# A change to a kernel

A Trainium2 kernel in raw Bass. Each change is traced through the code before it is run; then its result is given, and at the end why.

## The inputs

The reference program's inputs, by name, type and shape:

~~~text
x: float32 [4, 512, 256]
ctx_1024: float32 [4, 512, 256]
L0_ffn_kernel: bfloat16 [256, 256]
L0_ffn_input_scale: float32 [1]
L0_ffn_kernel_scale: float32 [1]
L0_ffn_bias: bfloat16 [256]
L1_xattn_Wq: float32 [256, 256]
L1_xattn_Wkv: float32 [512, 256]
L1_xattn_Wproj: float32 [256, 256]
L1_xattn_bproj: float32 [256]
L1_ffn_router_weight: float32 [8, 256]
L1_ffn_router_bias: float32 [8]
L1_ffn_gate_up_proj: float32 [8, 1024, 256]
L1_ffn_gate_up_proj_bias: float32 [8, 1024]
L1_ffn_down_proj: float32 [8, 256, 512]
L1_ffn_down_proj_bias: float32 [8, 256]
~~~

## The kernel

This version passes the check below. Parts that the changes do not touch are left out, as marked.

~~~python
from contextlib import ExitStack
import concourse.bass as bass
import math
import numpy as np
from concourse import mybir
F32, F16, BF16, I32 = mybir.dt.float32, mybir.dt.float16, mybir.dt.bfloat16, mybir.dt.int32
ALU, ACT, AX = mybir.AluOpType, mybir.ActivationFunctionType, mybir.AxisListType
P = 128
B, S, D = 4, 512, 256
H, HD = 16, 16
T = S // P
KD = D // P
NT = B * T
E, I = 8, 512
# ... lines 15 to 17 left out
HH = H // 2
# ... lines 19 to 24 stand in the diff
KR = 3 * HD
# ... lines 26 to 31 left out
EB = 4
# ... lines 33 to 38 left out
XW = D + E
GU, DN = KD * 2 * I, IT * D
WSTEP = 1024
WP = (GU + DN) // WSTEP
EARLY_E = 6
# ... lines 44 to 47 left out
HI = B * S // P
FIRST = NT - T
# ... lines 50 to 52 left out
def need(eng, sem, value):
    if not (isinstance(value, int) and value <= 0):
        eng.wait_ge(sem, value)
# ... lines 56 to 99 left out
    out["before"] = np.tile((np.arange(E)[None, :] < np.arange(E)[:, None]).astype(np.float32)[None], (P, 1, 1))
    out["route_consts"] = np.concatenate([out.pop(name).reshape(P, -1) for name, _ in ROUTE_CONSTS], axis=1)
    return out
def route_parts(consts, table=ROUTE_CONSTS):
    parts, at = {}, 0
    for name, shape in table:
        n = math.prod(shape)
        part = consts[:, at:at + n]
# ... lines 108 to 114 stand in the diff
    at = [n_no // 2]
    def room(n):
        at[0] += n
        return raw[:, at[0] - n:at[0]]
    by_tile = lambda a: a.rearrange("p (e t) -> p e t", e=E)
    parts["high_token"] = room(HI * E * FIRST // 2).bitcast(F16).rearrange("p (h x) -> p h x", h=HI)
# ... lines 121 to 127 stand in the diff
    square = lambda a: a.rearrange("p t (i j) -> p t i j", i=E)
# ... lines 129 to 137 left out
def weigh_experts(dve, done, tmp, chosen, combine):
    expo, total = tmp[4], tmp[3]
    done(dve.tensor_tensor(expo[:], expo[:], chosen.rearrange("p e t -> p t e"), ALU.mult))
    done(dve.tensor_reduce(total[:], expo[:], AX.X, ALU.add))
    done(dve.reciprocal(total[:], total[:]))
    done(dve.tensor_tensor(expo[:], expo[:], total[:, :, None].to_broadcast([P, T, E]), ALU.mult))
    done(dve.tensor_scalar(combine, expo[:], 1 / (WS * WS), None, ALU.mult))
class Experts:
    pass
def expert_stage(keep, sem, gu_ps, misc, sc, w, raw_next):
    m = Experts()
    m.gu_ps, m.dn_ps, m.tr_ps, m.w, m.raw_next = gu_ps, misc, sc, w, raw_next
# ... lines 150 to 154 left out
    m.h16 = [h[:, i] for i in range(2)]
    m.prod, m.y_raw = m.prod_room[:, 0:2], m.prod_room[:, 2:4].rearrange("p i (r d) -> p i r d", r=2)
    m.low_hot = m.low_room[:].rearrange("p i s -> p (i s)").bitcast(F16).rearrange("p (e l t) -> p e l t", e=E, l=P)
# ... lines 158 to 160 left out
    tails = [w[i][:, EARLY_E:, :].rearrange("p e c -> p (e c)").bitcast(F32) for i in range(2)]
    m.gx_early = tails[0][:, 0:EB * 2 * XW].rearrange("p (i r c) -> p i r c", i=EB, r=2)
    at = [0]
    def room(*shape):
        n = math.prod(shape)
        at[0] += n
        part = tails[1][:, at[0] - n:at[0]]
        if len(shape) == 1:
# ... lines 169 to 174 stand in the diff
    m.step_of, m.base_left, m.twice_no = room(E), room(E), room(NP)
    m.g_in = [sem(f"g_in{i}") for i in range(GX)]
    m.list_ok, m.share_of_ok, m.share_ok = sem("list_ok"), sem("share_of_ok"), sem("share_ok")
    m.bias_of_ok, m.bias_put = sem("bias_of_ok"), sem("bias_put")
    m.x_tr, m.xt_ok = sem("x_tr"), sem("xt_ok")
    m.gate_mm, m.up_mm = sem("gate_mm"), sem("up_mm")
    m.glu_ok, m.up_ok, m.up_cut, m.prod_ok = sem("glu_ok"), sem("up_ok"), sem("up_cut"), sem("prod_ok")
    m.h_hi, m.h_lo = sem("h_hi"), sem("h_lo")
# ... lines 183 to 186 left out
def parts(i):
# ... lines 188 to 190 left out
def gathered(m, i):
    return m.gx_early[:, i] if i < EB else m.gx[:, i % GX]
def turned(m, i):
# ... lines 194 to 201 stand in the diff
                                in_offset=bass.IndirectOffsetOnAxis(ap=m.block_rows[:, i, r:r + 1], axis=0),
                                bounds_check=n - 1).then_inc(m.g_in[i % GX], 16)
def take_turned(act, m, i):
    act.wait_ge(m.x_tr, i + 1)
# ... lines 206 to 214 left out
        ins = act.activation(m.glu[:, half, cols], m.gu_ps[:, 2 * half, cols], ACT.Gelu_apprx_sigmoid,
                             bias=m.bias_now[:, i % 4, r, it:it + 1], scale=1 / WS)
    ins.then_inc(m.glu_ok, 1)
def take_up(act, m, n):
    i, half = n // 2, n % 2
    act.wait_ge(m.up_mm, n + 1)
    for q, r, cols in parts(i):
        it = 2 * half + q
# ... lines 223 to 232 stand in the diff
    need(dve, m.bias_put, i)
    n = 2 if single(i) else 1
    dve.tensor_tensor(bias_of[:, 0:n], bias16[:].rearrange("p e j -> p j e")[:, None].to_broadcast([P, n, 8, E]),
                      own[:, 0:n, None, :].to_broadcast([P, n, 8, E]), ALU.mult).then_inc(m.bias_of_ok, 1)
    dve.wait_ge(m.bias_of_ok, i + 1)
    dve.tensor_reduce(m.bias_now[:, i % 4, 0:n, :], bias_of[:, 0:n], AX.X, ALU.add).then_inc(m.bias_put, 1)
def put_prod(dve, m, n):
    dve.wait_ge(m.up_ok, n + 1)
    dve.tensor_scalar(m.up[:, n % 2, :], m.up[:, n % 2, :], WS * (1 - LIMIT), WS * (1 + LIMIT), ALU.max, ALU.min).then_inc(m.up_cut, 1)
    dve.wait_ge(m.up_cut, n + 1)
    dve.wait_ge(m.glu_ok, n + 1)
    need(dve, m.h_hi, n - 1)
    dve.scalar_tensor_tensor(m.prod[:, n % 2, :], m.glu[:, n % 2, :], GLU_LIMIT, m.up[:, n % 2, :],
                             ALU.min, ALU.mult).then_inc(m.prod_ok, 1)
def put_low(dve, m, n):
    dve.wait_ge(m.h_hi, n + 1)
    dve.tensor_tensor(m.h16[1][:, n % 4].rearrange("p i r -> p (i r)"), m.prod[:, n % 2, :],
                      m.h16[0][:, n % 4].rearrange("p i r -> p (i r)"), ALU.subtract).then_inc(m.h_lo, 1)
# ... lines 251 to 253 left out
        _, values = nc.values_load_multi_w_load_instructions(
            m.early_table[0:1, k, s:s + n], engines=(engine,), min_val=0, max_val=hi,
            skip_runtime_bounds_check_because="counted over the first experts, at most their number")
# ... lines 257 to 263 left out
def turn_rows(pe, m, ident16, i):
    pe.wait_ge(m.g_in[i % GX], (i // GX + 1) * 32)
# ... lines 266 to 272 left out
def gate_or_up(pe, m, n, g):
    i, half = n // 2, n % 2
    pe.wait_ge(m.xt_ok, i + 1)
    need(pe, (m.glu_ok, m.up_ok)[g], n - 1)
    for q, r, cols in parts(i):
        own = slice(cols.start - q * ROWS, cols.stop - q * ROWS)
        for kd in range(KD):
            col = kd * 2 * I + g * I + (2 * half + q) * P
            for j, (wi, xi) in enumerate(WX):
                ins = pe.matmul(m.gu_ps[:, 2 * half + g, cols], weights(m, i, r, wi, slice(col, col + P)),
                                m.xt[:, i % 2, kd, xi, own], start=(j == 0 and kd == 0), stop=(j == 2 and kd == KD - 1))
    ins.then_inc((m.gate_mm, m.up_mm)[g], 1)
def xattn_ffn_moe_kernel(nc, t, out):
# ... lines 286 to 291 left out
    with ExitStack() as both:
        def keep(name, shape, dt=F32):
            return both.enter_context(nc.sbuf_tensor(name, shape, dt))
        def sem(name):
            return both.enter_context(nc.semaphore(name))
        raw = keep("raw", [P, GU + DN])
        bias16, logit, ident16 = keep("bias16", [P, E, 8]), keep("logit", [P, NT, E]), keep("ident16", [P, P], F16)
        chosen, combine = keep("chosen", [P, E, NT + 1], F16), keep("combine", [P, NT, E])
# ... lines 300 to 302 left out
        tmp = above, equal, keep("rank", [P, T, E]), keep("top", [P, T]), keep("expo", [P, T, E])
# ... lines 304 to 307 left out
        raw_next = keep("raw_next", [P, GU + DN])
        misc, sc, gu_ps = (both.enter_context(nc.psum_tensor(name, [P, n, 512], F32)) for name, n in (("misc", 2), ("sc", 2), ("gu_ps", 4)))
# ... lines 310 to 328 left out
def load_expert(sp, t, raw, w_in, e):
    gu = t["gate_up_t"].rearrange("e (k p) j -> e p k j", k=KD)[e]
    sp.dma_start(raw[:, 0:GU].rearrange("p (k j) -> p k j", k=KD), gu).then_inc(w_in, 16)
    dn = t["down_t"].rearrange("e (k p) d -> e p k d", k=IT)[e]
    sp.dma_start(raw[:, GU:].rearrange("p (k d) -> p k d", k=IT), dn).then_inc(w_in, 16)
def phase_a(nc, t, out, stack0_d, stack1_d, max_d, x_d, xr_d, raw, raw_next, w, bias16, routing, ident16, prep, m):
    with ExitStack() as ctx:
        def sb(name, shape, dt=F32):
            return ctx.enter_context(nc.sbuf_tensor(name, shape, dt))
        def sem(name):
            return ctx.enter_context(nc.semaphore(name))
# ... lines 340 to 343 left out
        x_b, xq_t, y_a, y_b, x3, t1 = (prep[n] for n in ("x_b", "xq_t", "y_a", "y_b", "x3", "t1"))
# ... lines 345 to 351 stand in the diff
        half_power = sb("half_power", [P, T])
# ... lines 353 to 373 left out
        x4 = x_an[:].rearrange("p t d -> p (t d)").bitcast(F16).rearrange("p (u k h n) -> p u k h n", u=2, k=KD, h=2)
        misc, sc, st, pv = m.dn_ps, m.tr_ps, m.gu_ps[:, 0:2, :], m.gu_ps[:, 2:4, :]
# ... lines 376 to 418 left out
        den_mm, den_rec, den_spread, den_turn = (sem(f"den_{n}") for n in ("mm", "rec", "spread", "turn"))
        o_norm = sem("o_norm")
        x_bias = sem("x_bias")
        pr_mm, pr_x = sem("pr_mm"), sem("pr_x")
        row_hi, row_lo = sem("row_hi"), sem("row_lo")
        tr4, t4_ok = sem("tr4"), sem("t4_ok")
        rt_mm, rt_ok = sem("rt_mm"), sem("rt_ok")
        w_in, w_hi, w_lo = [sem(f"w_in{i}") for i in range(2)], sem("w_hi"), sem("w_lo")
        x_out = sem("x_out")
        chosen_zero, zero_ok = sem("chosen_zero"), sem("zero_ok")
        list_in, list_pre, list_step, list_low, list_mm, list_took = (sem(f"list_{n}") for n in ("in", "pre", "step", "low", "mm", "took"))
        choose_step, rt_exp, weigh_step, share_out = sem("choose_step"), sem("rt_exp"), sem("weigh_step"), sem("share_out")
        flat = lambda ap: ap.rearrange("p t d -> p (t d)")
        heads = lambda ap: ap[:].rearrange("p c (h d) -> p c h d", d=HD)
        LAST = B - 1
# ... lines 434 to 438 left out
        ARGS = {}
        ARGS |= {name: TURN0 for name in ("turn0", "turn0_high", "turn0_low", "turn0_store")}
        ARGS |= {name: halves for name in ("normalise_a", "o_part", "o_rest", "root_a", "rows_high", "rows_low", "stats_a",
                                        "copy_q", "linear", "linear_add", "linear_scale", "o_add", "o_proj",
                                        "stack0", "state", "state_low", "state_sum", "turn3", "turn3_take", "turn4",
                                        "turn4_take", "turn_q", "v", "v_take")}
        ARGS |= {name: range(4) for name in ("qk", "qk_high", "qk_low", "qk_store")}
        ARGS |= {name: quads for name in ("den", "den_rec", "den_spread", "den_turn", "max_copy", "max_split",
                                        "max_store", "max_turn", "o_norm", "o_take", "stack1")}
# ... lines 448 to 454 stand in the diff
        ARGS |= {name: range(SLOTS) for name in ("exp", "score")}
        ARGS |= {name: pieces for name in ("w_high", "w_low")}
        ARGS |= {name: chunks for name in ("r_mask", "r_scores")}
        ARGS |= {name: tiles for name in ("max_reduce", "maxima")}
# ... lines 459 to 479 left out
        def bank(name, arg, i=0):
            pair, n = bank_no[name, arg]
            return (misc if pair == "misc" else sc)[:, (n + i) % 2, :]
# ... lines 483 to 642 left out
        def _(pool):
# ... lines 644 to 681 left out
            def early_gather(b, i):
# ... lines 683 to 688 left out
        def _(act):
# ... lines 690 to 730 left out
            def r_take_(b, arg):
# ... lines 732 to 735 left out
                act.activation(o_r[:, n % 2, :], bank("r_outs", arg), ACT.Copy).then_inc(r_take, 1)
# ... lines 737 to 742 left out
            def turn3_take(b, k):
                act.wait_ge(tr3, b * 2 + k + 1)
                need(act, qk_mm, b * 4)
                act.activation(x3[:, k, :], bank("turn3", k), ACT.Copy).then_inc(t3_ok, 1)
            def qk_high(b, n):
                act.wait_ge(qk_mm, b * 4 + n + 1)
                need(act, st1_out[n % 2], (b * 4 + 2 * (n // 2)) * 16)
                act.activation(t1[0][:, n % 2, :], bank("qk", n), ACT.Copy).then_inc(qk_hi, 1)
# ... lines 751 to 756 left out
            def exp(b, slot):
                n = b * SLOTS + slot
                for i in range(2):
# ... lines 760 to 762 left out
                    act.activation(p32[n // 2 % RING][:, 2 * (n % 2) + i, :], st[:, i, :], ACT.Exp, scale=QSCALE).then_inc(s_exp, 1)
            def o_take_(b, q):
                act.wait_ge(pv_mm, b * SLOTS // 2 + 4 * (q + 1))
# ... lines 766 to 771 stand in the diff
            def w_high(_, arg):
# ... lines 773 to 776 left out
                act.activation(w[0][:, e, cols], (raw, raw_next)[e % 2][:, cols], ACT.Copy, scale=WS).then_inc(w_hi, 1)
            def route_exp(b, _):
                act.wait_ge(choose_step, (b + 1) * CHOOSE_STEPS)
                act.activation(tmp[4][:], tmp[4][:], ACT.Exp).then_inc(rt_exp, 1)
            run({"route_exp": route_exp, "normalise": normalise, "normalise_a": normalise_a, "turn0_high": turn0_high, "state_low": state_low, "r_take": r_take_,
# ... lines 782 to 788 stand in the diff
                count = [0]
                def done(ins):
                    count[0] += 1
                    ins.then_inc(sem_, 1)
                    dve.wait_ge(sem_, count[0])
# ... lines 794 to 806 left out
            def quantise_weights(b, _):
# ... lines 808 to 811 left out
                done, count = steps(w8_step)
# ... lines 813 to 899 left out
            def quantise(b, i):
                count = [(0, 3, 5)[i]]
# ... lines 902 to 957 left out
            def den_rec_(b, q):
# ... lines 959 to 961 left out
                dve.reciprocal(rden[:], (sc[:, 0, :] if last_quad(b, q) else bank("den", q))[:, 0:T * 4]).then_inc(den_rec, 1)
            def o_norm_(b, q):
                dve.wait_ge(den_turn, b * QUADS + q + 1)
                need(dve, pr_mm, b * 2)
                dve.tensor_tensor(o_t[:, q, :], sc[:, 0, :] if last_quad(b, q) else bank("den_turn", q), o_raw[:, q % 2, :], ALU.mult).then_inc(o_norm, 1)
            def x_bias_(b, _):
                dve.wait_ge(x_back, (b + 1) * 16)
                dve.tensor_tensor(x_a[:], x_a[:], biasp[:, None, :].to_broadcast([P, T, D]), ALU.add).then_inc(x_bias, 1)
            def o_add(b, u):
                dve.wait_ge(x_bias, b + 1)
                dve.wait_ge(pr_mm, b * 2 + u + 1)
                xs = x_a[:, 2 * u:2 * u + 2, :].rearrange("p t d -> p (t d)")
                dve.tensor_tensor(xs, bank("o_part" if b == LAST else "o_proj", u), xs, ALU.add).then_inc(pr_x, 1)
# ... lines 975 to 989 left out
            def rows_low(b, u):
# ... lines 991 to 996 stand in the diff
                                         1 / WS, bias_r[:, None, :].to_broadcast([P, T, E]), ALU.mult, ALU.add).then_inc(rt_ok, 1)
            def w_low(_, arg):
                e, i = arg
                dve.wait_ge(w_hi, e * WP + i + 1)
                cols = slice(i * WSTEP, (i + 1) * WSTEP)
                dve.scalar_tensor_tensor(w[1][:, e, cols], (raw, raw_next)[e % 2][:, cols], WS, w[0][:, e, cols],
                                         ALU.mult, ALU.subtract).then_inc(w_lo, 1)
            def counted(sem_, at):
                count = [at]
                def done(ins):
                    count[0] += 1
                    ins.then_inc(sem_, 1)
                    dve.wait_ge(sem_, count[0])
                return done, count
            def list_place(b, _):
                done, _ = counted(list_step, 0)
                pre = sc[:, 1, 0:E * (FIRST + 1)].rearrange("p (e t) -> p e t", e=E)
                dve.wait_ge(list_pre, 1)
# ... lines 1015 to 1021 left out
            def list_high(b, _):
                done, _ = counted(list_step, 6)
                over = lambda a: a[:, None, :].to_broadcast([P, HI, E * FIRST])
                dve.wait_ge(list_in, 16)
                done(dve.tensor_tensor(lists["high_token"], lists["high_no"], over(lists["high16"].rearrange("p e t -> p (e t)")), ALU.is_equal))
# ... lines 1027 to 1033 stand in the diff
                dve.wait_ge(list_mm, last)
                dve.tensor_copy(lists["rows_first"][:, first * HI:last * HI], sc[:, 1, 256 + first * HI:256 + last * HI]).then_inc(list_took, 1)
            def list_early(b, _):
                done, count = counted(list_step, 8)
# ... lines 1038 to 1065 left out
            def early_rows(b, i):
                if i == 0:
                    dve.wait_ge(list_took, 1)
# ... lines 1069 to 1073 left out
            def choose(b, _):
# ... lines 1075 to 1077 left out
                done, count = counted(choose_step, b * CHOOSE_STEPS)
                tiles_ = slice(b * T, (b + 1) * T)
                choose_experts(dve, done, logit[:, tiles_, :], route_const["before"], tmp, chosen[:, :, tiles_])
                assert count[0] == (b + 1) * CHOOSE_STEPS
            def weigh(b, _):
                dve.wait_ge(rt_exp, b + 1)
                done, count = counted(weigh_step, b * WEIGH_STEPS)
                tiles_ = slice(b * T, (b + 1) * T)
                weigh_experts(dve, done, tmp, chosen[:, :, tiles_], combine[:, tiles_, :])
                assert count[0] == (b + 1) * WEIGH_STEPS
# ... lines 1088 to 1094 stand in the diff
                 "quantise": quantise, "copy_q": copy_q, "linear_add": linear_add,
                 "qk_low": qk_low, "max_reduce": max_reduce, "max_split": max_split, "max_copy": max_copy,
                 "den_rec": den_rec_, "o_norm": o_norm_, "x_bias": x_bias_, "o_add": o_add,
                 "stats_a": stats_a, "rows_low": rows_low, "route_take": route_take, "w_low": w_low})
        @block.tensor
        def _(pe):
# ... lines 1101 to 1312 left out
            def o_part(b, u):
# ... lines 1314 to 1316 left out
            def o_rest(b, u):
                pe.wait_ge(o_norm, (b + 1) * QUADS)
                project(bank("o_part", u), u, (QUADS - 1,)).then_inc(pr_mm, 1)
            def turn4(b, u):
# ... lines 1321 to 1329 left out
                ins.then_inc(tr4, 1)
            def route(b, _):
# ... lines 1332 to 1334 left out
                pe.wait_ge(t4_ok, (b + 1) * 2)
# ... lines 1336 to 1340 left out
                ins.then_inc(rt_mm, 1)
            def list_pre_(b, _):
                pe.wait_ge(m_cp, B * QUADS)
                pe.wait_ge(list_in, 16)
                pe.wait_ge(choose_step, LAST * CHOOSE_STEPS)
                pre = sc[:, 1, 0:E * (FIRST + 1)].rearrange("p (e t) -> p e t", e=E)
                pe.matmul(pre, lists["lower"], chosen[:, :, 0:FIRST + 1], start=True, stop=False, skip_group_check=True)
                for i in range(FIRST):
                    ins = pe.matmul(pre[:, :, i + 1:], lists["ones"], chosen[:, :, i:i + 1].to_broadcast([P, E, FIRST - i]),
                                    start=False, stop=(i == FIRST - 1), skip_group_check=True)
                ins.then_inc(list_pre, 1)
# ... lines 1352 to 1358 stand in the diff
                if i == 0:
                    pe.wait_ge(list_took, 2)
# ... lines 1361 to 1364 left out
            def early_gate(b, arg):
# ... lines 1366 to 1371 stand in the diff
                        m.pe_regs["early", s] = m.pe_regs[1, s]
# ... lines 1373 to 1387 left out
CHOOSE_STEPS, WEIGH_STEPS = 7, 5
EARLY_STEP = 8 + 11
def phase_m(nc, t, out, xr_d, w, raw, raw_next, bias16, routing, ident16, m):
    with ExitStack() as ctx:
        def sb(name, shape, dt=F32):
            return ctx.enter_context(nc.sbuf_tensor(name, shape, dt))
        def sem(name):
            return ctx.enter_context(nc.semaphore(name))
        SPARE = E * HI
        GROUPS = ((0, 1), (1, E))
# ... lines 1398 to 1404 stand in the diff
        high16, low16 = (sb(name, [P, E, T], F16) for name in ("high16", "low16"))
        low_hot = m.low_hot
# ... lines 1407 to 1411 left out
        half_hot, half_by = (sb(name, [P, HALF_SLOTS, E]) for name in ("half_hot", "half_by"))
# ... lines 1413 to 1424 stand in the diff
        late_in, late_hi, late_lo = sem("late_in"), sem("late_hi"), sem("late_lo")
        m.dn_mm, y_add, y_ok = sem("dn_mm"), sem("y_add"), sem("y_ok")
        y_out = sem("y_out")
        flat = lambda a: a[:].rearrange("p a b -> p (a b)")
# ... lines 1429 to 1432 left out
        def _(sp):
# ... lines 1434 to 1440 stand in the diff
                load_expert(sp, t, raw_next, late_in, e)
        @block.scalar
        def _(act):
            def unit(n):
                take_gate(act, m, n)
                take_up(act, m, n)
            def late_high(n):
                e, i = LATE_PIECES[n]
                if n == 0:
                    act.wait_ge(m.x_tr, EB)
                    act.wait_ge(m.share_ok, EB)
                act.wait_ge(late_in, (e - EARLY_E + 1) * 2 * 16)
                cols = slice(i * WSTEP, (i + 1) * WSTEP)
                act.activation(w[0][:, e, cols], raw_next[:, cols], ACT.Copy, scale=WS).then_inc(late_hi, 1)
            def scale_y(i):
                act.wait_ge(y_add, i + 1)
                act.wait_ge(m.share_ok, i + 1)
                need(act, y_out, 32 * (i - 1))
                for r in range(2):
                    if i == NB - 1 and r == 1:
                        act.wait_ge(y_add, i + 2)
# ... lines 1462 to 1469 stand in the diff
            take_high(act, m, 4)
            unit(5)
            take_high(act, m, 5)
# ... lines 1473 to 1488 left out
        def _(pool):
# ... lines 1490 to 1493 left out
            def add_rows(i):
# ... lines 1495 to 1497 left out
                if single(i):
                    if i + GX + 1 < NB:
                        gather_rows(pool, m, xr_d, i + GX + 1)
                    pool.wait_ge(y_out, 32 * i + 16)
# ... lines 1502 to 1512 stand in the diff
                if not single(i) and i + GX + 1 < NB:
                    gather_rows(pool, m, xr_d, i + GX + 1)
# ... lines 1515 to 1517 left out
        def _(dve):
            count = [0]
            def done(ins):
                count[0] += 1
                ins.then_inc(rt, 1)
# ... lines 1523 to 1533 stand in the diff
            done(dve.tensor_scalar(high16[:], high[:], ROUND, None, ALU.subtract))
# ... lines 1535 to 1543 stand in the diff
                dve.tensor_tensor(low_hot[:, e], lists["low_no"][:, :, 0:T], low16[:, e, None, :].to_broadcast([P, P, T]),
                                  ALU.is_equal).then_inc(low_ok, 1)
            def take_rows(g):
# ... lines 1547 to 1549 left out
                dve.tensor_tensor(rows[:, at], tr_ps[:, 1, 256 + first * HI:256 + last * HI], lists["rows_first"][:, at], ALU.add).then_inc(rows_ok, 1)
# ... lines 1551 to 1577 left out
                done(dve.tensor_tensor(more[:], const["before"], odd[:, None, :].to_broadcast([P, E, E]), ALU.mult))
# ... lines 1579 to 1621 left out
            def list_rows(i):
# ... lines 1623 to 1636 left out
            def take_share(i):
# ... lines 1638 to 1641 left out
                dve.tensor_reduce(share[:, i, :], share_of[:], AX.X, ALU.add).then_inc(m.share_ok, 1)
# ... lines 1643 to 1648 left out
            def collect(i):
                if i == 0:
                    dve.wait_ge(bias_in, 16)
                down = lambda r: dn_ps[:, down_bank(i, r), r * D:(r + 1) * D]
                if i < EB:
                    load_early(nc, m, m.dve_regs, 1, 2 * i // 4 * 4, EARLY_E - 1, mybir.EngineType.DVE)
                    at = [bass.ds(m.dve_regs[1, 2 * i + r], 1) for r in range(2)]
                elif i in HALF_OF:
                    at = [bass.ds(look_up_half(1, HALF_OF[i] + r, E - 1), 1) for r in range(2)]
                else:
                    at = [slice(0, 1) if i == EB else bass.ds(look_up(1, PAIR_OF[i], E - 1), 1)] * 2
                dve.wait_ge(m.dn_mm, i + 1)
                need(dve, y_ok, i - 1)
                if single(i) or i == NB - 1:
                    for r in range(2):
                        if i == NB - 1 and r == 1:
                            dve.wait_ge(m.dn_mm, i + 2)
                        ins = dve.scalar_tensor_tensor(y_raw[:, i % 2, r, :], bias_d[:, at[r], :].rearrange("p o d -> p (o d)"), WS * WS,
                                                       down(r), ALU.mult, ALU.add)
                        if i == NB - 1 or r == 1:
                            ins.then_inc(y_add, 1)
                else:
# ... lines 1671 to 1682 stand in the diff
            lay_table()
            take_rows(1)
            list_rows(EB + 1)
# ... lines 1686 to 1716 left out
        def _(pe):
# ... lines 1718 to 1741 left out
            def gate_up(i, half):
                if half == 0 and PAIR_OF.get(i) in FIRST_BLOCK:
                    pe.wait_ge(late_lo, (FIRST_BLOCK.index(PAIR_OF[i]) + 1) * WP)
                if half == 0 and i == MIXED[0]:
                    pe.wait_ge(late_lo, len(LATE_PIECES))
                gate_or_up(pe, m, 2 * i + half, 0)
                gate_or_up(pe, m, 2 * i + half, 1)
            def down(i):
                need(pe, y_add, i - 1)
                for its, rs in [(range(IT), (0, 1))] if i < NB - 1 else [(range(IT), (0,)), (range(IT), (1,))]:
                    if i == NB - 1 and rs == (1,):
                        pe.wait_ge(y_add, i)
                    for it in its:
                        if it % 2 == 0 and rs[0] == 0:
                            pe.wait_ge(m.h_lo, 2 * i + it // 2 + 1)
                        for j, (wi, hi) in enumerate(WX):
                            for r in rs:
                                ins = pe.matmul(dn_ps[:, down_bank(i, r), r * D:(r + 1) * D],
                                                h16[hi][:, (2 * i + it // 2) % 4, it % 2, r * P:(r + 1) * P],
                                                weights(m, i, r, wi, slice(GU + it * D, GU + (it + 1) * D)),
                                                start=(it == 0 and j == 0 and r == rs[0]), stop=(it == IT - 1 and j == 2),
                                                skip_group_check=True)
                    ins.then_inc(m.dn_mm, 1)
            def list_expert(e):
                pe.wait_ge(low_ok, e + 1)
                if e == 1:
                    pe.wait_ge(rows_ok, 1)
                for tile in range(T):
# ... lines 1770 to 1776 stand in the diff
            for i in range(T):
# ... lines 1778 to 1788 stand in the diff
            for i in range(2, NB):
# ... lines 1790 to 1802 left out
CHOSEN_STEP = 5
# ... lines 1804 to 1835 stand in the diff
     "next_ctx": ((76,), (200,), (462,)),
# ... lines 1837 to 1888 left out
     "max_split": ((204, 265, 321, 392), (483, 557, 624, 714), (797, 866, 925, 987), (1049, 1106, 1178, 1240)),
# ... lines 1890 to 1901 stand in the diff
     "state": ((5, 17), (86, 101), (227, 316), (504, 563)),
# ... lines 1903 to 1926 left out
     "values": ((224, 241, 253, 260, 300, 326, 332, 358, 379, 400, 421, 434, 463, 474, 480, 490), (521, 529, 539, 553,
        601, 615, 644, 651, 677, 695, 705, 742, 766, 788, 803, 805), (837, 845, 855, 869, 900, 913, 935, 949, 970,
# ... lines 1929 to 1935 stand in the diff
}
# ... lines 1937 to 1939 left out
def kernel(**inputs):
# ... lines 1941 to 1943 left out
    flat = a["ctx_1024"].reshape(B * S, D)
# ... lines 1945 to 1965 left out
~~~

## The check

Each version is built for the chip and then run in the instruction-level simulator with its race detector on. The run must end, and the outputs must be finite and agree with the reference within bounds. A version can fail by a data race, a semaphore race, a deadlock, NaN or inf, wrong values, a read of memory that it has not written, or a refusal by the build. The simulator fills memory that was never written with NaN and refuses most reads of bytes that still belong to an earlier tile.

## Change 1, to the kernel above

~~~diff
--- before.py
+++ after.py
@@ -19,6 +19,7 @@
 QUADS = H // 4
 RING = 3
 GX = 4
+LOW_HOT = 4
 WX = ((0, 0), (0, 1), (1, 0))
 RM = 6
 ROW = 64
@@ -108,7 +109,7 @@
         parts[name] = part if len(shape) == 1 else part.rearrange("p (a b) -> p a b", a=shape[0])
         at += n
     return parts
-def list_parts(raw, raw_next):
+def list_parts(raw):
     n_no = sum(math.prod(shape) for _, shape in LIST_NO)
     parts = dict(numbers=raw[:, 0:n_no // 2].bitcast(F16))
     parts |= route_parts(parts["numbers"], LIST_NO)
@@ -121,7 +122,6 @@
     parts["rows_first"] = room(E * HI)
     parts["place"], parts["high"], parts["unchosen"] = (by_tile(room(E * FIRST)) for _ in range(3))
     parts["high16"], parts["low16"] = (by_tile(room(E * FIRST // 2).bitcast(F16)) for _ in range(2))
-    parts["low_hot"] = raw_next[:].bitcast(F16).rearrange("p (n l t) -> p n l t", l=P, t=FIRST)
     return parts
 def choose_experts(dve, done, logit, before, tmp, chosen):
     above, equal, rank, top, expo = tmp
@@ -169,6 +169,9 @@
             return part
         names = " ".join("abcd"[:len(shape)])
         return part.rearrange(f"p ({names}) -> p {names}", **{x: k for x, k in zip("abcd", shape)})
+    one_hot = lambda a: a.bitcast(F16).rearrange("p (l t) -> p l t", l=P)
+    n_gx, n_hot = EB * 2 * XW, P * FIRST // 2
+    m.low_first = [one_hot(tails[0][:, n_gx:n_gx + n_hot])] + [one_hot(room(n_hot)) for _ in range(LOW_HOT - 1)]
     m.early_of, m.early_hot = room(2, 8, E), room(2 * EB, E)
     m.whole, m.whole_n, m.whole_sum, m.whole_ends = room(EARLY_E, FIRST), room(EARLY_E), room(EARLY_E, EARLY_E), room(EARLY_E)
     m.past, m.spent, m.first, m.expert = room(2 * EB, EARLY_E), room(2 * EB, EARLY_E), room(2 * EB), room(2 * EB)
@@ -194,8 +197,9 @@
     return m.tr_ps[:, 1 if i < 2 else 0 if i <= EB else i % 2, :].bitcast(F16)
 def gather_rows(pool, m, xr_d, i):
     pool.wait_ge(m.list_ok, i + 1)
-    need(pool, m.x_tr, i - GX + 1)
-    need(pool, m.share_ok, i - GX + 1)
+    if i >= EB + GX:
+        pool.wait_ge(m.x_tr, i - GX + 1)
+        pool.wait_ge(m.share_ok, i - GX + 1)
     n = (B - 1) * S if i < EB else B * S
     for r in range(2):
         pool.indirect_dma_start(out=gathered(m, i)[:, r, :], out_offset=None, in_=xr_d[0:n],
@@ -223,10 +227,14 @@
         ins = act.activation(m.up[:, half, cols], m.gu_ps[:, 2 * half + 1, cols], ACT.Identity,
                              bias=m.bias_now[:, i % 4, r, 4 + it:5 + it])
     ins.then_inc(m.up_ok, 1)
+def take_high_early(pool, m, n):
+    pool.wait_ge(m.prod_ok, n + 1)
+    pool.tensor_copy(m.h16[0][:, n % 4].rearrange("p i r -> p (i r)"), m.prod[:, n % 2, :]).then_inc(m.h_hi, 1)
 def take_high(act, m, n):
+    if n == 4:
+        act.wait_ge(m.h_hi, n)
     act.wait_ge(m.prod_ok, n + 1)
-    if n >= 4:
-        need(act, m.dn_mm, n // 2 - 1)
+    need(act, m.dn_mm, n // 2 - 1)
     act.activation(m.h16[0][:, n % 4].rearrange("p i r -> p (i r)"), m.prod[:, n % 2, :], ACT.Copy).then_inc(m.h_hi, 1)
 def put_bias(dve, m, bias16, bias_of, own, i):
     need(dve, m.up_ok, 2 * (i - 3))
@@ -345,7 +353,7 @@
         x_q = x_b
         logit, chosen, combine, consts, tmp, base, zero16 = routing
         route_const = route_parts(consts)
-        lists = list_parts(raw, raw_next)
+        lists = list_parts(raw)
         ctx_n = ctx_pad[:, 0:T * D].rearrange("p (t d) -> p t d", t=T)
         chunk_decay, causal, ident = prep["chunk_decay"], prep["causal"], sb("ident", [P, P])
         ident_bf = prep["ident_bf"]
@@ -448,7 +456,7 @@
         ARGS |= {name: range(E) for name in ("w_load", "list_low", "list_rows")}
         ARGS |= {name: range(2) for name in ("list_take", "early_take")}
         ARGS |= {name: range(3) for name in ("early_turn",)}
-        ARGS |= {name: range(EB) for name in ("early_rows", "early_bias", "early_gather", "early_up", "early_glu", "early_high", "early_prod", "early_low")}
+        ARGS |= {name: range(EB) for name in ("early_rows", "early_bias", "early_gather", "early_up", "early_glu")}
         ARGS |= {name: [(n, g) for n in range(4) for g in range(2)] for name in ("early_gate",)}
         ARGS |= {name: range(3) for name in ("normalise", "quantise", "root", "stats")}
         ARGS |= {name: twos for name in ("r_add", "r_back", "r_outs", "r_take")}
@@ -766,6 +774,8 @@
                 need(act, o_norm, b * QUADS + q - 1)
                 act.activation(o_raw[:, q % 2, :], pv[:, q % 2, :], ACT.Copy).then_inc(o_take, 1)
             def turn4_take(b, u):
+                if b == LAST:
+                    return
                 act.wait_ge(tr4, b * 2 + u + 1)
                 need(act, rt_mm, b)
                 act.activation(x4[:, u].rearrange("p k h n -> p (k h n)"), bank("turn4", u).bitcast(F16), ACT.Copy).then_inc(t4_ok, 1)
@@ -782,7 +792,7 @@
                  "linear_scale": linear_scale, "turn3_take": turn3_take, "qk_high": qk_high, "v_take": v_take, "exp": exp, "o_take": o_take_,
                  "rows_high": rows_high, "turn4_take": turn4_take, "w_high": w_high,
                  "early_take": lambda b, i: take_turned(act, m, i), "early_glu": lambda b, n: take_gate(act, m, n),
-                 "early_up": lambda b, n: take_up(act, m, n), "early_high": lambda b, n: take_high(act, m, n)})
+                 "early_up": lambda b, n: take_up(act, m, n)})
         @block.vector
         def _(dve):
             def steps(sem_):
@@ -991,6 +1001,12 @@
                 two = slice(2 * u, 2 * u + 2)
                 dve.wait_ge(row_hi, b * 2 + u + 1)
                 dve.tensor_tensor(x_rows[:, two, 1, :], x_an[:, two, :], x_rows[:, two, 0, :], ALU.subtract).then_inc(row_lo, 1)
+            def turn4_copy(b, u):
+                if b < LAST:
+                    return
+                dve.wait_ge(tr4, b * 2 + u + 1)
+                need(dve, rt_mm, b)
+                dve.tensor_copy(x4[:, u].rearrange("p k h n -> p (k h n)"), bank("turn4", u).bitcast(F16)).then_inc(t4_ok, 1)
             def route_take(b, _):
                 dve.wait_ge(rt_mm, b + 1)
                 dve.scalar_tensor_tensor(logit[:, b * T:(b + 1) * T, :], bank("route", 0)[:, 0:T * E].rearrange("p (t e) -> p t e", t=T),
@@ -1027,7 +1043,7 @@
                 done(dve.tensor_tensor(lists["high_token"], lists["high_token"], over(lists["token"]), ALU.mult))
             def list_low_(b, e):
                 need(dve, list_mm, e - LOW_HOT + 1)
-                dve.tensor_tensor(lists["low_hot"][:, e % LOW_HOT], lists["low_no"],
+                dve.tensor_tensor(m.low_first[e % LOW_HOT], lists["low_no"],
                                   lists["low16"][:, e, None, :].to_broadcast([P, P, FIRST]), ALU.is_equal).then_inc(list_low, 1)
             def list_take(b, part):
                 first, last = ((0, EARLY_E), (EARLY_E, E))[part]
@@ -1088,7 +1104,7 @@
             run({"list_place": list_place, "list_high": list_high, "list_low": list_low_, "list_take": list_take,
                  "list_early": list_early, "list_used": list_used, "early_rows": early_rows,
                  "early_bias": lambda b, i: put_bias(dve, m, bias16, m.early_of, m.early_hot[:, 2 * i:2 * i + 2, :], i),
-                 "early_prod": lambda b, n: put_prod(dve, m, n), "early_low": lambda b, n: put_low(dve, m, n),
+                 "turn4_take": turn4_copy,
                  "quantise_weights": quantise_weights, "choose": choose, "weigh": weigh,
                  "stats": stats, "normalise": normalise, "rotate": rotate, "turn0_low": turn0_low,
                  "state_sum": state_sum, "state_low": state_low, "r_mask": r_mask_, "r_add": r_add_,
@@ -1352,7 +1368,7 @@
             def list_rows(b, e):
                 pe.wait_ge(list_low, e + 1)
                 for i in range(FIRST):
-                    ins = pe.matmul(sc[:, 1, 256 + e * HI:256 + (e + 1) * HI], lists["low_hot"][:, e % LOW_HOT, :, i],
+                    ins = pe.matmul(sc[:, 1, 256 + e * HI:256 + (e + 1) * HI], m.low_first[e % LOW_HOT][:, :, i],
                                     lists["high_token"][:, :, e * FIRST + i], start=(i == 0), stop=(i == FIRST - 1))
                 ins.then_inc(list_mm, 1)
             def early_turn(b, i):
@@ -1366,6 +1382,7 @@
                 n, g = arg
                 if (n, g) == (0, 0):
                     pe.wait_ge(list_step, EARLY_STEP)
+                    pe.wait_ge(w_lo, EARLY_E * WP)
                     for s in (0, 4):
                         load_early(nc, m, m.pe_regs, 1, s, EARLY_E - 1, mybir.EngineType.PE)
                     for s in range(2 * EB):
@@ -1398,7 +1415,7 @@
         LAST = slice((B - 1) * T, B * T)
         logit, chosen, combine, consts, tmp, base, zero16 = routing
         const = route_parts(consts)
-        lists = list_parts(raw, raw_next)
+        lists = list_parts(raw)
         high_hot, high_token = (sb(name, [P, HI, E * T], F16) for name in ("high_hot", "high_token"))
         bias_d, counts, steps = sb("bias_d", [P, E, D]), sb("counts", [P, E]), sb("steps", [P, E])
         unchosen, place, high = (sb(name, [P, E, T]) for name in ("unchosen", "place", "high"))
@@ -1413,12 +1430,12 @@
         half_base, half_add = (sb(name, [P, 2, HALF_SLOTS]) for name in ("half_base", "half_add"))
         rows = sb("rows", [P, SPARE + 2 * E], I32)
         block_rows, share, share_of = m.block_rows, m.share, m.share_of
-        bias_of, euler = sb("bias_of", [P, 2, 8, E]), sb("euler", [P, T * E])
+        bias_of = sb("bias_of", [P, 2, 8, E])
         m.gx = sb("gx", [P, GX, 2, XW])
         y_raw, y = m.y_raw, sb("y", [P, 2, 2, D])
         h16, dn_ps, tr_ps = m.h16, m.dn_ps, m.tr_ps
         bias_in, share_out = sem("bias_in"), sem("m_share_out")
-        euler_ok, rt, rt_exp = sem("euler_ok"), sem("rt"), sem("m_rt_exp")
+        rt, rt_exp = sem("rt"), sem("m_rt_exp")
         pre_mm = sem("pre_mm")
         low_ok, rows_mm = sem("low_ok"), sem("rows_mm")
         table_ok, rows_ok, half_ok = sem("table_ok"), sem("rows_ok"), sem("half_table_ok")
@@ -1434,7 +1451,7 @@
             sp.dma_start(flat(bias_d), t["L1_ffn_down_proj_bias"].rearrange("e d -> (e d)")[None, :]
                          .to_broadcast([P, E * D])).then_inc(bias_in, 16)
             load_expert(sp, t, raw_next, late_in, EARLY_E)
-            sp.wait_ge(rt, PLACE_STEPS + WEIGH_STEPS)
+            sp.wait_ge(rt, PLACE_STEPS + 2 + WEIGH_STEPS)
             sp.dma_start(xr_d.rearrange("(t p) c -> p t c", p=P)[:, LAST, D:], combine[:, LAST, :]).then_inc(share_out, 16)
             for e in range(EARLY_E + 1, E):
                 sp.wait_ge(late_lo, (e - EARLY_E) * WP)
@@ -1462,8 +1479,11 @@
                     ins = act.activation(y[:, i % 2, r, :], y_raw[:, i % 2, r, :], ACT.Copy, scale=share[:, i, r:r + 1])
                     if i == NB - 1 or r == 1:
                         ins.then_inc(y_ok, 1)
+            unit(2)
+            act.wait_ge(rt, CHOOSE_STEPS)
+            act.activation(tmp[4][:], tmp[4][:], ACT.Exp).then_inc(rt_exp, 1)
             take_turned(act, m, 2)
-            take_high(act, m, 3)
+            unit(3)
             unit(4)
             take_turned(act, m, 3)
             scale_y(0)
@@ -1502,11 +1522,8 @@
                 if i == NB - 1:
                     pool.wait_ge(y_ok, i + 2)
                 add_tile(i, 1)
-            expo = flat(tmp[4])
-            pool.memset(euler[:], math.e).then_inc(euler_ok, 1)
-            pool.wait_ge(euler_ok, 1)
-            pool.wait_ge(rt, CHOOSE_STEPS)
-            pool.tensor_tensor(expo, euler[:], expo, ALU.pow).then_inc(rt_exp, 1)
+            for n in range(4):
+                take_high_early(pool, m, n)
             pool.wait_ge(share_out, 16)
             gather_rows(pool, m, xr_d, GX)
             for i in range(NB):
@@ -1523,11 +1540,14 @@
                 dve.wait_ge(rt, count[0])
             pre = tr_ps[:, 1, 0:E * (T + 1)].rearrange("p (e t) -> p e t", e=E)
             over = lambda a: a[:, None, :].to_broadcast([P, HI, E * T])
+            put_prod(dve, m, 0)
             choose_experts(dve, done, logit[:, LAST, :], const["before"], tmp, chosen[:, :, LAST])
             done(dve.scalar_tensor_tensor(unchosen[:], chosen[:, :, LAST], -1.0, const["behind"][:, None, LAST].to_broadcast([P, E, T]),
                                           ALU.add, ALU.mult))
             done(dve.scalar_tensor_tensor(unchosen[:], unchosen[:], -MIDDLE, base[:, :, None].to_broadcast([P, E, T]), ALU.add, ALU.add))
             assert count[0] == CHOOSE_STEPS + 2
+            put_prod(dve, m, 1)
+            put_low(dve, m, 0)
             dve.wait_ge(pre_mm, 1)
             done(dve.tensor_tensor(place[:], pre[:, :, 0:T], unchosen[:], ALU.add))
             done(dve.tensor_scalar(high[:], place[:], 1 / P, ROUND, ALU.mult, ALU.add))
@@ -1535,9 +1555,7 @@
             done(dve.scalar_tensor_tensor(low16[:], high16[:], -float(P), place[:], ALU.mult, ALU.add))
             done(dve.tensor_tensor(counts[:], pre[:, :, T], m.base_left, ALU.add))
             assert count[0] == PLACE_STEPS
-            dve.wait_ge(rt_exp, 1)
-            weigh_experts(dve, done, tmp, chosen[:, :, LAST], combine[:, LAST, :])
-            assert count[0] == PLACE_STEPS + WEIGH_STEPS
+            put_low(dve, m, 1)
             done(dve.tensor_tensor(high_hot[:], lists["high_no"][:, :, 0:E * T], over(flat(high16)), ALU.is_equal))
             done(dve.tensor_tensor(high_token[:], high_hot[:], over(lists["token_last"]), ALU.mult))
             def low_one_hot(e):
@@ -1671,12 +1689,18 @@
                     dve.scalar_tensor_tensor(y_raw[:, i % 2], bias_d[:, at[0], :].to_broadcast([P, 2, D]), WS * WS,
                                              dn_ps[:, i % 2, :].rearrange("p (r d) -> p r d", r=2), ALU.mult, ALU.add).then_inc(y_add, 1)
             low_one_hot(0)
+            put_prod(dve, m, 2)
+            dve.wait_ge(rt_exp, 1)
+            weigh_experts(dve, done, tmp, chosen[:, :, LAST], combine[:, LAST, :])
+            assert count[0] == PLACE_STEPS + 2 + WEIGH_STEPS
             take_rows(0)
             list_rows(EB)
-            put_low(dve, m, 3)
-            collect(0)
+            put_low(dve, m, 2)
+            put_prod(dve, m, 3)
             take_share(0)
             take_share(1)
+            collect(0)
+            put_low(dve, m, 3)
             for e in range(1, E):
                 low_one_hot(e)
             put_prod(dve, m, 4)
@@ -1770,7 +1794,8 @@
                     ins = pe.matmul(tr_ps[:, 1, 256 + e * HI:256 + (e + 1) * HI], low_hot[:, e, :, tile], high_token[:, :, e * T + tile],
                                     start=(tile == 0), stop=(tile == T - 1))
                 ins.then_inc(rows_mm, 1)
-            down(0)
+            gate_or_up(pe, m, 2, 1)
+            gate_or_up(pe, m, 3, 0)
             pe.wait_ge(rt, CHOSEN_STEP)
             pre = tr_ps[:, 1, 0:E * (T + 1)].rearrange("p (e t) -> p e t", e=E)
             pe.matmul(pre, lists["lower"], chosen[:, :, FIRST:], start=True, stop=False, skip_group_check=True)
@@ -1778,11 +1803,12 @@
                 ins = pe.matmul(pre[:, :, i + 1:], lists["ones"], chosen[:, :, FIRST + i:FIRST + i + 1].to_broadcast([P, E, T - i]),
                                 start=False, stop=(i == T - 1), skip_group_check=True)
             ins.then_inc(pre_mm, 1)
+            gate_or_up(pe, m, 3, 1)
             gate_up(2, 0)
+            down(0)
+            list_expert(0)
             turn_x(3)
-            gate_or_up(pe, m, 5, 0)
-            list_expert(0)
-            gate_or_up(pe, m, 5, 1)
+            gate_up(2, 1)
             down(1)
             for e in range(1, E):
                 list_expert(e)
@@ -1804,32 +1830,28 @@
 LATE_FROM, HALVES_FROM = 5, 11
 FIRST_BLOCK = [math.ceil(((B * S * TOPK - (E - e) * B * S) / P - 2 * EB - e) / 2) for e in range(EARLY_E, E)]
 PLACE_STEPS = CHOOSE_STEPS + 7
-LOW_HOT = 4
 AWAKE = dict(r_scores=3, turn3=16, score=2, den=3, den_turn=6, o_proj=3, turn4=4, route=3)
 GLU_LIMIT = LIMIT / (1.0 + math.exp(-1.702 * LIMIT))
 ORDER = {
-     "o_part": ((), (), (), (1290.5, 1294.5)),
+     "o_part": ((), (), (), (1298.5, 1303.2)),
      "o_rest": ((), (), (), (1303, 1304)),
      "list_load": ((), (), (), (1240.5,)),
-     "list_pre": ((), (), (), (1245.05,)),
+     "list_pre": ((), (), (), (1243.5,)),
      "list_place": ((), (), (), (1245.1,)),
      "list_high": ((), (), (), (1245.5,)),
-     "list_low": ((), (), (), (1260, 1261, 1262, 1263, 1272, 1275, 1283.1, 1283.2)),
-     "list_rows": ((), (), (), (1264.5, 1265.5, 1268, 1270.5, 1274.5, 1277, 1287, 1287.5)),
-     "list_take": ((), (), (), (1280, 1288)),
-     "list_early": ((), (), (), (1264,)),
+     "list_low": ((), (), (), (1245.6, 1245.7, 1245.8, 1245.9, 1272, 1275, 1283, 1285)),
+     "list_rows": ((), (), (), (1267.5, 1273.5, 1280.5, 1289.5, 1291.5, 1294.5, 1296.5, 1296.7)),
+     "list_take": ((), (), (), (1295.2, 1297)),
+     "list_early": ((), (), (), (1246,)),
      "list_used": ((), (), (), (1286.1,)),
-     "early_rows": ((), (), (), (1282, 1282.1, 1282.2, 1282.3)),
-     "early_bias": ((), (), (), (1286.2, 1286.3, 1289, 1289.1)),
-     "early_gather": ((), (), (), (1283.1, 1283.2, 1283.3, 1283.4)),
-     "early_turn": ((), (), (), (1294.7, 1304.4, 1311)),
-     "early_take": ((), (), (), (1296.3, 1304.6)),
-     "early_gate": ((), (), (), (1296.5, 1298.5, 1301.5, 1304.2, 1305.2, 1305.9, 1306.7, 1310)),
-     "early_glu": ((), (), (), (1297.5, 1302.5, 1305.72, 1306.7)),
-     "early_up": ((), (), (), (1299.5, 1304.5, 1306.1, 1311)),
-     "early_prod": ((), (), (), (1302.5, 1305.5, 1306.55, 1312)),
-     "early_high": ((), (), (), (1305, 1306.2, 1311.5)),
-     "early_low": ((), (), (), (1304.7, 1306.3, 1313)),
+     "early_rows": ((), (), (), (1295.4, 1295.41, 1295.42, 1295.43)),
+     "early_bias": ((), (), (), (1287.1, 1287.2, 1287.3, 1287.4)),
+     "early_gather": ((), (), (), (1296.1, 1300.5, 1300.6, 1300.7)),
+     "early_turn": ((), (), (), (1301.6, 1304.1, 1311)),
+     "early_take": ((), (), (), (1303.5, 1304.6)),
+     "early_gate": ((), (), (), (1304.2, 1304.3, 1306.65, 1306.7, 1310)),
+     "early_glu": ((), (), (), (1305.75, 1306.75)),
+     "early_up": ((), (), (), (1306.1, 1306.9)),
      "turn0_store": ((10, 16, 28, 32), (94, 99, 132, 144), (232, 249, 350, 377), (541, 561, 636, 658)),
      "stack0": ((36, 52), (142, 168), (369, 412), (653, 740)),
      "qk_store": ((37, 41, 128, 150), (174, 176, 346, 360), (495, 497, 669, 684), (817, 818, 953, 974)),
@@ -1890,12 +1912,12 @@
      "max_copy": ((208, 269, 335, 395), (492, 560, 635, 717), (808, 870, 928, 994), (1053, 1112, 1188, 1245)),
      "den_rec": ((278, 373, 442, 503), (581, 679, 756, 819), (879, 964, 1020, 1068), (1160, 1216, 1271, 1299)),
      "o_norm": ((288, 393, 454, 586), (612, 691, 763, 828), (886, 981, 1034, 1080), (1185, 1229, 1281, 1302)),
-     "x_bias": ((134,), (721,), (989,), (1284,)),
+     "x_bias": ((134,), (721,), (989,), (1290,)),
      "o_add": ((603, 618), (857, 871), (1093, 1099), (1305.0, 1305.3)),
      "stats_a": ((625, 625.01), (909, 909.01), (1128, 1128.01), (1305.1, 1305.4)),
      "rows_low": ((656, 656.01), (933, 933.01), (1162, 1162.01), (1306.5, 1306.7)),
      "route_take": ((738,), (1001,), (1199,), (1318,)),
-     "w_low": ((1056, 1063, 1074, 1084, 1085, 1086, 1107, 1113, 1120, 1137, 1145, 1151, 1171, 1190, 1223, 1245.2, 1245.3, 1245.4),),
+     "w_low": ((1056, 1063, 1074, 1084, 1085, 1086, 1107, 1113, 1120, 1137, 1145, 1151, 1171, 1190, 1223, 1272.5, 1276, 1284),),
      "choose": ((739,), (1007,), (1201,)),
      "weigh": ((761,), (1028,), (1209,)),
      "turn0": ((6, 12, 21, 23), (87, 92, 125, 133), (226, 233, 338, 351), (510, 547, 622, 637)),
@@ -1929,7 +1951,7 @@
         983, 998, 1010, 1024, 1037, 1046, 1059), (1103, 1117, 1130, 1141, 1158, 1183, 1197, 1207, 1232, 1244, 1255,
         1264, 1274, 1286, 1292, 1296)),
      "den": ((275, 368, 440, 498), (577, 675, 752, 813), (877, 958, 1018, 1067), (1153, 1212, 1270, 1298)),
-     "den_turn": ((281, 387, 446, 580), (608, 687, 760, 826), (883, 977, 1027, 1072), (1173, 1221, 1276, 1301)),
+     "den_turn": ((281, 387, 446, 580), (608, 687, 760, 826), (883, 977, 1027, 1072), (1173, 1221, 1279.5, 1301)),
      "o_proj": ((587, 602), (832, 860), (1083, 1090), ()),
      "turn4": ((660, 727), (937, 985), (1168, 1180), (1306.6, 1306.8)),
      "route": ((732,), (993,), (1193,), (1317,)),
~~~

### Trace

1. Hunks in order.
- `LOW_HOT = 4` moves to the top; `list_parts` loses `raw_next` and `low_hot`.
- `m.low_first`: four F16 one-hot buffers in `tails[0]` and `tails[1]` of `w`.
- `gather_rows`: waits on `x_tr` and `share_ok` only for `i >= EB + GX`.
- New `take_high_early` on Pool (`prod_ok`, `h_hi`, `h16[0]`, `prod`); `take_high` gains a wait on `h_hi` at n = 4.
- `ARGS`, `run` tables: `early_high`, `early_prod`, `early_low` leave phase A.
- `turn4_take` for the last batch moves from ACT to DVE (`tr4`, `rt_mm`, `t4_ok`, `x4`).
- `list_low_` and `list_rows` use `m.low_first`; `early_gate` gains a wait on `w_lo`.
- Phase M: `euler` goes, the routing exp moves to ACT, SP's wait on `rt` grows by 2, and ACT, DVE and PE sequences are reordered.
- `ORDER`: new positions; `early_gate` keeps 5 entries, `early_glu` and `early_up` keep 2.

2. Does `low_first` fit? GU + DN = 2048 + 1024 = 3072 (WP = 3, matching 18 `w_low` entries for 6 experts). If `w` is 16-bit, a tail holds 2 × 3072 / 2 = 3072 fp32. FIRST = 12, so `n_hot` = 128 × 12 / 2 = 768 and `n_gx` = 4 × 2 × 264 = 2112. `tails[0]` ends at 2880, inside 3072. `tails[1]` takes 3 × 768 = 2304. The printed rooms add 128 + 64 + 72 + 6 + 36 + 6 + 48 + 48 + 8 + 8 + 8 + 8 = 440, total 2744, plus `NP` and whatever lines 169 to 174 leave unprinted. That leaves 328 fp32.

3. Who else writes the tails? `late_high` writes `w[0][:, e]` for e ≥ 6 in phase M, and `w_high` covers only experts below `EARLY_E`. `list_low_` writes slot `e % 4` after `need(dve, list_mm, e - 3)`; for e = 4 that is `list_mm` ≥ 1, the end of PE's reads of slot 0. `list_rows` waits `list_low` ≥ e + 1. The slot is written before its first read.

4. PSUM bank `sc[:, 1]` in phase A. `list_pre` moves to 1243.5 behind `pe.wait_ge(m_cp, B * QUADS)`; `max_copy` sits on DVE at 1245, and its PE producer `max_turn` has no printed position. `list_rows` now runs to 1296.7 and `list_take(0)` to 1295.2. `list_rows(6)` at 1296.5 writes columns 352 onward of the bank that `list_take(0)` reads at columns 256 to 351. The printed `list_rows` waits only `list_low` ≥ 7. In the old order `list_low(6)` at 1283.1 came after `list_take(0)` at 1280 on DVE, so `list_low` ≥ 7 placed the matmuls behind the copy. Now `list_low(6)` is at 1283 and `list_low(7)` at 1285, both before `list_take(0)` at 1295.2.

5. Is there another path from `list_take(0)` to `list_rows(6)`? The copy starts once `list_mm` ≥ 6, that is when `list_rows(5)` (1294.5) completes. PE entries between 1294.5 and 1296.5 include `values` at 1296, which waits on softmax products; a DVE producer of those would need a position after 1295.2, and no printed entry shows one. `early_turn(0)` waits `list_took` ≥ 2, but at 1301.6, too late. So DVE's read of `sc[:, 1]` can overlap the 12 matmuls of `list_rows(6)` into the same bank on all 128 partitions. The Trainium skill, in "PSUM — Partial Sum Buffer", states that two engines on one bank and quadrant collide even on disjoint columns. This access is unordered in the printed lines.

6. Accumulation bits. Each `list_rows(e)` starts with `start=(i == 0)`, which clears the bits of the bank but keeps the data. Groups follow one another on PE, so finished columns stay valid for `list_take`.

7. `w_lo` moves to 1272.5, 1276 and 1284. `early_gate` waits `w_lo` ≥ 18, reached at 1284, before 1304.2. `list_load` writes `raw` at 1240.5; the late pieces 15 to 17 belong to expert 5 and read `raw_next`, which no longer holds `low_hot`. This closes.

8. Counts across the phases. Phase A issues gates (0,0), (0,1), (1,0), (1,1), (2,0), `glu` 0 and 1, and `up` 0 and 1. Phase M's PE issues (2,1), (3,0), (3,1), then `gate_up(2, 0)` (n = 4) and `gate_up(2, 1)` (n = 5). ACT runs `unit(2)`, `unit(3)`, `unit(4)`. `gate_mm` and `up_mm` rise in order of n. Gate (3,0) needs `glu_ok` ≥ 2 and (2,1) needs `up_ok` ≥ 1, both met in phase A.

9. Deadlock in phase M? `unit(2)` overwrites `glu[:, 0]` and `up[:, 0]`; the waits for that are in lines left out, and `put_prod(0)` is DVE's first step. `put_prod(1)` needs `h_hi` ≥ 0. `put_low(0)` needs Pool's n = 0, which needs only `prod_ok` ≥ 1. `pre_mm` follows gate (3,0) and `rt` ≥ 5. `put_prod(2)` needs `unit(2)` and `h_hi` ≥ 1. `rt_exp` follows `unit(2)` and `rt` ≥ 7. `take_rows(0)` needs `list_expert(0)`, which follows `gate_up(2, 0)` and `down(0)`. `gate_up(2, 0)` needs `xt_ok` ≥ 3, `glu_ok` ≥ 3 and `up_ok` ≥ 3; `down(0)` needs `h_lo` ≥ 2, given earlier. Gate (3,1) needs `up_ok` ≥ 2 only. Pool's n = 3 needs `put_prod(3)`, which comes after `list_rows(EB)` and needs `unit(3)`, which needs `put_prod(1)`. No printed cycle appears.

10. `h_hi` now has two incrementers. Pool gives 1 to 4, and ACT's n = 4 waits `h_hi` ≥ 4 first, so the increments are ordered. `put_prod(2)` rewrites `prod[:, 0]` after `h_hi` ≥ 1 and after `put_low(0)`, with waited DVE steps between them. Pool's copy is SBUF to SBUF, which is legal.

11. `rt`: `high_hot` and `high_token` now give 15 and 16, and the weighing gives 17 to 21, matching SP's `PLACE_STEPS + 2 + WEIGH_STEPS` = 21. The wait on `rt` for `high_token` is DVE's own, in `done`. `list_expert(0)` waits `low_ok` ≥ 1, which DVE raises after step 16.

12. `gather_rows` for i = 4 to 7 writes `m.gx` slots 0 to 3 for the first time, so dropping the waits is sound. `turn4_copy` keeps ACT's waits; `t4_ok` 7 and 8 follow `tr4` and `rt_mm` ≥ 3, which implies `t4_ok` ≥ 6.

13. Weighing. Space, counts and phase M close on printed lines. The open fault is step 5: `list_take(0)` reads `sc[:, 1]` while `list_rows(6)` writes that bank, and the ordering through `list_low` is gone. It comes in phase A, before anything in phase M. An indirect path through unprinted positions could still close it. The forecast is a PSUM bank race.

Verdict before the run: it fails with a data race (chance of passing: 42 in 100).

### Result

The version failed with a data race.

~~~text
PsumBankConflict: PSUM bank conflict (core 0): DVE READ(sc) and the earlier PE WRITE(sc) both use PSUM bank 3, partitions 0-31, and nothing orders them: the earlier instruction is PE instruction #2346 and engine DVE is only synchronized with PE instructions through #2328.
Prior Instruction I-6952 :  PE Matmult out=[dt.float32@sc_set+880:[[1024, 128], [1, 16]]] in=[dt.float16@raw_set+3541:[[6144, 128], [96, 16]], dt.float16@w1_set+21505:[[24576, 128], [12, 128]]] start_tensor_calc=False stop_tensor_calc=False tile_size=(128, 128) tile_position=(0, 0) 
Current Instruction I-3414 : DVE TensorCopy wait:S[list_mm]>=6 out=[dt.float32@raw_set+2496:[[3072, 128], [1, 96]]] in=[dt.float32@sc_set+768:[[1024, 128], [1, 96]]]  update:S[list_took]++1
~~~

## Trying a fix

Steps 4 and 5 found this. The PE write at sc_set+880 is list_rows(7), the second group of the pair; the DVE read at sc_set+768 is list_take(0). PE needs `list_took` ≥ 1 before list_rows(6), as `rows_ok` does in phase M; this keeps the new ORDER.

~~~diff
--- before.py
+++ after.py
@@ -1368,4 +1368,6 @@
             def list_rows(b, e):
                 pe.wait_ge(list_low, e + 1)
+                if e == EARLY_E:
+                    pe.wait_ge(list_took, 1)
                 for i in range(FIRST):
                     ins = pe.matmul(sc[:, 1, 256 + e * HI:256 + (e + 1) * HI], m.low_first[e % LOW_HOT][:, :, i],
~~~

`list_took` reaches 1 when the copy of `list_take(0)` completes, so PE's groups 6 and 7 both follow the read. The copy needs only `list_mm` ≥ 6, which `list_rows(5)` gives earlier, and it stands at 1295.2 against 1296.5, so a cycle is unlikely. No count changes. The remaining risk is a second fault in the reordered last batch or phase M, some of it on left-out lines, that this conflict hid. Chance of passing: 77 in 100.

The patched version passed the check.

The run confirms that one wait clears the conflict and that no second fault shows in the check; the patched version was not run on a chip. It cures the fault: expert 6 waits for the copy and expert 7 follows on PE. It gives up the overlap of those two groups with `list_take(0)` and keeps the new `ORDER`. Placing `list_low` 6 and 7 behind 1295.2 is another place, but takes back part of the schedule.

## Why change 1 failed

The rule appears in the message and in the Trainium skill, "PSUM — Partial Sum Buffer": two engines must not touch one bank and quadrant at once, even on disjoint columns. Before the change, `list_low` 6 and 7 were queued on DVE behind the copy. The new `ORDER` puts both in front of it, so `list_low` ≥ 7 no longer says that the copy is done.

A chip would be harmed whenever the two overlap: the page reports `PSUM_COLLISION` and wrong data for a colliding reader. Whether they overlap on a chip is not run.

The trace in hindsight. Steps 4 and 5 decided it.

Step 2 is false in "whatever lines 169 to 174 leave unprinted": the diff prints all six, and only `NP` is unknown. Its sums 2880, 440 and 2744 recount correctly, and `float16@w1_set` with row 24576 confirms the 16-bit guess.

Step 9 is false in saying that gate (3,1) needs `up_ok` ≥ 2 only: `gate_or_up` also waits `xt_ok` ≥ 2, which the two `early_take` entries of phase A give. Step 13 overstates in saying that space and phase M close on printed lines: `NP` is not printed, and some waits of phase M are left out.

The result settles step 13's doubt: no indirect path orders the pair. Steps 3 and 9 rested partly on left-out lines; the patched version passes the check with those places unchanged.

To carry over. When a change only moves positions in a hand-written schedule, take each PSUM bank that one engine uses while another still has accesses to make there, and check which wait held the later accesses back. If it was a semaphore raised by an instruction queued behind the first user, check that this instruction is still behind it, or that another wait now orders the pair.
